# A change to a kernel

A Trainium2 kernel in Tile. Each change is traced through the code before it is run; then its result is given, and at the end why.

## The inputs

The reference program's inputs, by name, type and shape:

~~~text
L0_attn_u: float32 [8, 512, 256]
L0_attn_in_proj_w: float32 [1552, 256]
L0_attn_conv_w: float32 [1024, 1, 4]
L0_attn_conv_b: float32 [1024]
L0_attn_dt_bias: float32 [8]
L0_attn_A_log: float32 [8]
L0_attn_D: float32 [8]
L0_attn_fc_D_w: float32 [8, 512]
L0_attn_norm_w: float32 [512]
L0_attn_out_proj_w: float32 [256, 512]
L0_ffn_Wr: float32 [256, 8]
L0_ffn_br: float32 [8]
L0_ffn_W1: float32 [8, 256, 1024]
L0_ffn_b1: float32 [8, 1024]
L0_ffn_W2: float32 [8, 1024, 256]
L0_ffn_b2: float32 [8, 256]
L1_attn_Wq: float32 [256, 256]
L1_attn_Wk: float32 [256, 256]
L1_attn_Wv: float32 [256, 256]
L1_attn_Wo: float32 [256, 256]
L1_attn_W_down_kv: float32 [256, 64]
L1_attn_W_up_k: float32 [64, 256]
L1_attn_W_up_v: float32 [64, 256]
L1_ffn_router_w: float32 [8, 256]
L1_ffn_router_b: float32 [8]
L1_ffn_experts_inter: float32 [7, 256, 1024]
L1_ffn_experts_out: float32 [7, 1024, 256]
~~~

## The kernel

This version passes the check below. Parts that the changes do not touch are left out, as marked.

~~~python
from contextlib import ExitStack
import concourse.bass as bass
import concourse.tile as tile
from concourse import mybir
from concourse._compat import with_exitstack
from concourse.masks import make_identity
FP = mybir.dt.float32
I32 = mybir.dt.int32
AF = mybir.ActivationFunctionType
ALU = mybir.AluOpType
AX = mybir.AxisListType
PSUM = bass.MemoryType.PSUM
DRAM = bass.MemoryType.DRAM
P = 128
B, S, DM = 8, 512, 256
NT = B * S
NTILE = NT // P
TPB = S // P
KC = DM // P
EPS = 1e-5
DI, NH, HD, DS = 512, 8, 64, 128
HC = DI // P
NXBC = 8
NE, FF = 8, 1024
FC = FF // P
NBLK = (NT + NE * (P - 1)) // P
CAP = NT // NE
NE1 = NE - 1
NSLOT1 = NE1 * CAP
HALF = CAP // 2
AH, AD, DL = 16, 16, 64
VW = AH * (AD + 1) + 16
CLAMP = 10000.0
DECAY = 0.01 * 0.01
def bc(ap, axis, shape):
    return ap.unsqueeze(axis).to_broadcast(shape)
@with_exitstack
def tile_kernel(ctx: ExitStack, tc: tile.TileContext, t, out: bass.AP):
    nc = tc.nc
    V, A, G, T, Y = nc.vector, nc.scalar, nc.gpsimd, nc.tensor, nc.sync
    const = ctx.enter_context(tc.tile_pool(name="const", bufs=1))
    res = ctx.enter_context(tc.tile_pool(name="res", bufs=1))
    dram = ctx.enter_context(tc.tile_pool(name="dram", bufs=1, space=DRAM))
    def ctile(name, shape, dtype=FP, pool=None):
        return (pool or const).tile(shape, dtype, name=name, tag=name)
    def load(name, shape, pool=None):
        w = ctile("w_" + name, shape, pool=pool)
        Y.dma_start(out=w, in_=t[name])
        return w
    ident = ctile("ident", [P, P])
    make_identity(nc, ident)
    ones = ctile("ones", [P, P])
    G.memset(ones, 1.0)
    def triangle(name, op, cm, step):
        m = ctile(name, [P, P])
        G.affine_select(out=m, in_=ones, pattern=[[step, P]], compare_op=op, fill=0.0, base=0, channel_multiplier=cm)
        return m
# ... lines 58 to 62 left out
    G.iota(pidx, pattern=[[0, 1]], base=0, channel_multiplier=1, allow_small_or_imprecise_dtypes=True)
    iota_e = ctile("iota_e", [P, NE])
    G.iota(iota_e, pattern=[[1, NE]], base=-NE, channel_multiplier=0, allow_small_or_imprecise_dtypes=True)
    iota_t = ctile("iota_t", [P, NTILE])
    G.iota(iota_t, pattern=[[P, NTILE]], base=0, channel_multiplier=0, allow_small_or_imprecise_dtypes=True)
    iota_b = ctile("iota_b", [P, NBLK])
    G.iota(iota_b, pattern=[[1, NBLK]], base=0, channel_multiplier=0, allow_small_or_imprecise_dtypes=True)
    zero = ctile("zero", [P, DM])
    G.memset(zero, 0.0)
    x_sb = res.tile([P, NTILE, DM], FP, name="x_sb", tag="x_sb")
    xnT = res.tile([P, KC, NT], FP, name="xnT", tag="xnT")
    xd0 = dram.tile([NBLK * P, DM], FP, name="xd0", tag="xd0")
    yd0 = dram.tile([NBLK * P, DM], FP, name="yd0", tag="yd0")
    xd1 = dram.tile([NSLOT1, DM], FP, name="xd1", tag="xd1")
    yd1 = dram.tile([NSLOT1 + 1, DM], FP, name="yd1", tag="yd1")
    for b in range(B):
# ... lines 79 to 81 left out
        )
    def clear(dst, rows):
        n = rows // P
        A.dma_start(out=dst.rearrange("(p r) d -> p r d", p=P), in_=bc(zero, 1, [P, n, DM]))
    clear(xd0, NBLK * P)
    clear(xd1, NSLOT1)
    A.dma_start(out=yd1[NSLOT1 : NSLOT1 + 1, :], in_=zero[0:1, :])
    def norm_and_project(xn, w_proj, n_proj, proj, pool, psum):
        for b in range(B):
            mv = pool.tile([P, TPB, 2], FP, name="mv", tag="mv")
            for c in range(TPB):
                st = pool.tile([P, 6], FP, name="st", tag="st", bufs=4)
                V.bn_stats(st, x_sb[:, b * TPB + c, :])
                V.bn_aggr(mv[:, c, :], st)
            ve = pool.tile([P, TPB], FP, name="ve", tag="ve")
# ... lines 97 to 103 left out
            for k in range(KC):
                tp = psum.tile([P, S], FP, name="tp", tag="tp", bufs=3)
# ... lines 106 to 108 left out
            pp = psum.tile([P, TPB, n_proj], FP, name="pp", tag="pp", bufs=2)
# ... lines 110 to 116 left out
    def rsqrt(pool, v, shape):
        sq = pool.tile(shape, FP, name="rq_s", tag="rq_s")
        A.activation(sq, v, AF.Sqrt)
        r = pool.tile(shape, FP, name="rq_r", tag="rq_r")
        V.reciprocal(r, sq)
        h = pool.tile(shape, FP, name="rq_h", tag="rq_h")
        V.tensor_tensor(h, r, r, ALU.mult)
        V.tensor_tensor(h, h, v, ALU.mult)
        V.tensor_scalar(h, h, -0.5, 1.5, ALU.mult, ALU.add)
        V.tensor_tensor(r, r, h, ALU.mult)
        return r
    E3 = [P, NTILE, NE]
    def softmax_experts(pool, logits, bias):
        pr = pool.tile(E3, FP, name="pr", tag="pr")
        V.tensor_tensor(pr, logits, bc(bias, 1, E3), ALU.add)
        m = pool.tile([P, NTILE], FP, name="sm_m", tag="sm_m")
        V.tensor_reduce(m, pr, AX.X, ALU.max)
        V.tensor_tensor(pr, pr, bc(m, 2, E3), ALU.subtract)
        A.activation(pr, pr, AF.Exp)
        V.tensor_reduce(m, pr, AX.X, ALU.add)
        V.reciprocal(m, m)
        V.tensor_tensor(pr, pr, bc(m, 2, E3), ALU.mult)
        return pr
    def first_max(pool, pr, tag):
        m = pool.tile([P, NTILE], FP, name="fm_m" + tag, tag="fm_m" + tag)
        V.tensor_reduce(m, pr, AX.X, ALU.max)
        oh = pool.tile(E3, FP, name="fm_o" + tag, tag="fm_o" + tag)
        V.tensor_tensor(oh, pr, bc(m, 2, E3), ALU.is_equal)
        V.tensor_tensor(oh, oh, bc(iota_e, 1, E3), ALU.mult)
        i = pool.tile([P, NTILE], FP, name="fm_i" + tag, tag="fm_i" + tag)
        V.tensor_reduce(i, oh, AX.X, ALU.min)
        V.tensor_tensor(oh, bc(i, 2, E3), bc(iota_e, 1, E3), ALU.is_equal)
        return m, oh
    def ranks(pool, psum, mask):
        flat = mask.rearrange("p t e -> p (t e)")
        pre = psum.tile([P, NTILE * NE], FP, name="pre", tag="pp", bufs=2)
        T.matmul(pre, row_lt, flat, start=True, stop=True)
        tot = psum.tile([P, NTILE * NE], FP, name="tot", tag="pp", bufs=2)
        T.matmul(tot, ones, flat, start=True, stop=True)
        total = pool.tile(E3, FP, name="rk_t", tag="rk_t")
# ... lines 157 to 159 left out
        while sh < NTILE:
            nxt = pool.tile(E3, FP, name="rk_c", tag="rk_c", bufs=2)
# ... lines 162 to 165 left out
        rank = pool.tile(E3, FP, name="rk_r", tag="rk_r")
        V.tensor_tensor(rank, cum, total, ALU.subtract)
        V.tensor_tensor(rank, rank, pre.rearrange("p (t e) -> p t e", e=NE), ALU.add)
        n = pool.tile([P, NE], FP, name="rk_n", tag="rk_n")
        V.tensor_copy(n, cum[:, NTILE - 1, :])
        return rank, n
    def slots_of(pool, oh, where, tag):
        pick = pool.tile(E3, FP, name="so_p", tag="so_p")
        V.tensor_tensor(pick, oh, where, ALU.mult)
        s = pool.tile([P, NTILE], FP, name="so_s" + tag, tag="so_s" + tag)
        V.tensor_reduce(s, pick, AX.X, ALU.add)
        return s
    l0 = ctx.enter_context(ExitStack())
    l0c = l0.enter_context(tc.tile_pool(name="l0c", bufs=1))
# ... lines 180 to 194 left out
    sel = l0c.tile([NH, HC, P], FP, name="sel", tag="sel")
# ... lines 196 to 204 left out
    dt = l0c.tile(D3, FP, name="dt", tag="dt")
    da = l0c.tile(D3, FP, name="da", tag="da")
    gate = l0c.tile([P, NTILE], FP, name="gate", tag="gate")
    slot0 = l0c.tile([P, NTILE], I32, name="slot0", tag="slot0")
    w_idx = l0c.tile([P, NBLK], I32, name="w_idx", tag="w_idx")
    blk_oh = l0c.tile([NE, NBLK], FP, name="blk_oh", tag="blk_oh")
    xs = ctx.enter_context(ExitStack())
    xn = xs.enter_context(tc.tile_pool(name="x0", bufs=1, side="right")).tile(
        [P, NTILE, DM], FP, name="xn0", tag="xn0"
    )
    with tc.tile_pool(name="r0", bufs=2) as pool, tc.tile_pool(name="r0b", bufs=1) as big, tc.tile_pool(
        name="r0p", bufs=2, space=PSUM
    ) as psum:
        proj = big.tile([P, NTILE, 2 * NH + NE], FP, name="proj0", tag="proj0")
# ... lines 219 to 223 left out
        over = big.tile([P, NE, NTILE], FP, name="over", tag="over")
        V.tensor_tensor(over, bc(n, 2, [P, NE, NTILE]), bc(iota_t, 1, [P, NE, NTILE]), ALU.is_gt)
        nb = big.tile([P, NE], FP, name="nb", tag="nb")
        V.tensor_reduce(nb, over, AX.X, ALU.add)
        end = big.tile([P, NE], FP, name="end", tag="end")
# ... lines 229 to 231 left out
        first = big.tile([P, NE], FP, name="first", tag="first")
# ... lines 233 to 237 left out
        past = big.tile(B3, FP, name="past", tag="past")
        V.tensor_tensor(past, bc(end[:, : NE - 1], 1, B3), bc(iota_b, 2, B3), ALU.is_le)
        be = big.tile([P, NBLK], FP, name="be", tag="be")
# ... lines 241 to 249 left out
        v = big.tile(D3, FP, name="sp_v", tag="sp_v")
        V.tensor_tensor(v, proj[:, :, : 2 * NH], bc(dt_bias, 1, D3), ALU.add)
        u = big.tile(D3, FP, name="sp_u", tag="sp_u")
        A.activation(u, v, AF.Abs)
        A.activation(u, u, AF.Exp, scale=-1.0)
        z = big.tile(D3, FP, name="sp_z", tag="sp_z")
# ... lines 256 to 258 left out
        z2 = big.tile(D3, FP, name="sp_z2", tag="sp_z2")
# ... lines 260 to 262 left out
        f2 = "p t e -> p (t e)"
# ... lines 264 to 269 left out
        ea = big.tile([P, 2 * NH], FP, name="ea", tag="ea")
# ... lines 271 to 273 left out
    with tc.tile_pool(name="m1", bufs=1) as p1, tc.tile_pool(name="m2", bufs=2) as p2, tc.tile_pool(
        name="mp", bufs=1, space=PSUM
    ) as psum, ExitStack() as es:
        def bank(name, shape):
            return psum.tile(shape, FP, name=name, tag="bank", bufs=4)
        def banks(name, shape):
            return psum.tile(shape, FP, name=name, tag="banks", bufs=2)
        def expert_block(j):
            xd = e2.tile([P, DM], FP, name="xd", tag="xd")
            Y.dma_start(out=xd, in_=xd0[j * P : (j + 1) * P, :])
            gat = dict(in_offset=bass.IndirectOffsetOnAxis(ap=w_idx[:, j : j + 1], axis=0), out_offset=None)
            w1 = e2.tile([P, KC * FF], FP, name="w1", tag="w1")
            G.indirect_dma_start(out=w1, in_=t["w1"], bounds_check=NE * P - 1, oob_is_err=False, **gat)
            w2 = e1.tile([P, FC * DM], FP, name="w2", tag="w2")
            G.indirect_dma_start(out=w2, in_=t["w2"], bounds_check=NE * P - 1, oob_is_err=False, **gat)
            b1 = e2.tile([P, FC], FP, name="b1", tag="b1")
            G.indirect_dma_start(out=b1, in_=t["b1"], bounds_check=NE * P - 1, oob_is_err=False, **gat)
            ohb = e2.tile([NE, P], FP, name="ohb", tag="ohb")
# ... lines 292 to 295 left out
            xdT = e2.tile([P, DM], FP, name="xdT", tag="xdT")
            A.copy(xdT, tp)
            hp = banks("h_ps", [P, FC, P])
            hT = e1.tile([P, FC, P], FP, name="hT", tag="hT")
# ... lines 300 to 314 left out
            yo = e2.tile([P, DM], FP, name="yo", tag="yo")
            A.copy(yo, yp)
            Y.dma_start(out=yd0[j * P : (j + 1) * P, :], in_=yo)
        def scan_chunk(c, d, b, xc, x_tok, b_tok, st, yT, step):
# ... lines 319 to 325 left out
            HP = [P, NH, HD]
            au = p1.tile(H3, FP, name="au", tag="au")
# ... lines 328 to 334 left out
            mt = p2.tile(H3, FP, name="mt", tag="mt")
# ... lines 336 to 338 left out
            cbm = p2.tile([P, P], FP, name="cbm", tag="cbm")
            V.tensor_tensor(cbm, cb, msk, ALU.mult)
            V.tensor_tensor(mt, mt, bc(cbm, 1, H3), ALU.mult)
            xdt = p2.tile([P, DI], FP, name="xdt", tag="xdt")
# ... lines 343 to 357 left out
            if not first:
                ar = p1.tile([P, NH, HD], FP, name="ar", tag="ar")
# ... lines 360 to 366 left out
                ex = p2.tile([P, HC, P], FP, name="ex", tag="ex")
# ... lines 368 to 373 left out
            if not last:
# ... lines 375 to 377 left out
                dec = p2.tile([P, 2, NH], FP, name="dec", tag="dec")
                A.activation(dec, dp, AF.Exp)
                xdd = p1.tile([P, DI], FP, name="xdd", tag="xdd")
# ... lines 381 to 392 left out
        def state_space(b):
            toks = slice(b * S, (b + 1) * S)
            zs = p1.tile([P, HC, S], FP, name="zs", tag="zs")
            xc = p1.tile([P, NXBC, S], FP, name="xc", tag="xc")
            for o in range(HC + NXBC):
# ... lines 398 to 406 left out
                cv = p2.tile([P, S], FP, name="cv", tag="cv")
# ... lines 408 to 413 left out
            x_tok = p1.tile([P, TPB, DI], FP, name="x_tok", tag="x_tok")
            b_tok = p1.tile([P, TPB, 2, P], FP, name="b_tok", tag="b_tok")
# ... lines 416 to 425 left out
            yT = p1.tile([P, HC, S], FP, name="yT", tag="yT")
# ... lines 427 to 429 left out
            fd = p1.tile([NH, S], FP, name="fd", tag="fd")
# ... lines 431 to 439 left out
            st = [p1.tile([P, DI], FP, name=f"st{d}", tag=f"st{d}") for d in range(2)]
# ... lines 441 to 452 left out
            ms = p2.tile([P, TPB], FP, name="ms", tag="ms")
# ... lines 454 to 461 left out
        done = 0
        for b in range(B):
            state_space(b)
            if b == 0:
                xs.close()
                e1 = es.enter_context(tc.tile_pool(name="e1", bufs=1, side="right"))
                e2 = es.enter_context(tc.tile_pool(name="e2", bufs=2, side="right"))
# ... lines 469 to 474 left out
            for i in range(NTILE - TPB if b == B - 1 else 0, NTILE if b == B - 1 else NTILE - TPB):
                yg = e2.tile([P, DM], FP, name="yg", tag="xd")
# ... lines 477 to 484 left out
    l1c = ctx.enter_context(tc.tile_pool(name="l1c", bufs=1))
    w_r = load("w_r", [P, KC, NE], l1c)
    rb = load("rb", [P, NE], l1c)
# ... lines 488 to 493 left out
    Y.dma_start(out=hv[:DL, :, :AD], in_=t["w_uv"])
    G.memset(hv[DL : DL + 1, :, AD : AD + 1], 1.0)
    NBAND = 2 * S - P
    band = l1c.tile([P, NBAND], FP, name="band", tag="band")
    G.iota(band, pattern=[[1, NBAND]], base=P - S, channel_multiplier=-1, allow_small_or_imprecise_dtypes=True)
    A.activation(band, band, AF.Abs)
    A.activation(band, band, AF.Exp, scale=-DECAY)
    slot1 = [l1c.tile([P, NTILE], I32, name=f"slot1{k}", tag=f"slot1{k}") for k in range(2)]
    wsel = [l1c.tile([P, NTILE], FP, name=f"wsel{k}", tag=f"wsel{k}") for k in range(2)]
    xn = xs.enter_context(tc.tile_pool(name="x1", bufs=1, side="right")).tile(
        [P, NTILE, DM], FP, name="xn1", tag="xn1"
    )
    with tc.tile_pool(name="r1", bufs=2) as pool, tc.tile_pool(name="r1b", bufs=1) as big, tc.tile_pool(
        name="r1p", bufs=2, space=PSUM
    ) as psum:
        proj = big.tile([P, NTILE, NE], FP, name="proj1", tag="proj1")
# ... lines 510 to 512 left out
        rest = big.tile(E3, FP, name="rest", tag="rest")
# ... lines 514 to 516 left out
        mask = big.tile(E3, FP, name="mask", tag="mask")
        for m, oh in ((m1, oh1), (m2, oh2)):
            pos = big.tile([P, NTILE], FP, name="pos", tag="pos")
# ... lines 520 to 522 left out
        rank, _ = ranks(big, psum, mask)
        noop = big.tile([P, NTILE], FP, name="noop", tag="noop")
        V.tensor_tensor(noop, pr[:, :, NE1], mask[:, :, NE1], ALU.mult)
        valid = big.tile(E3, FP, name="valid", tag="valid")
        V.tensor_scalar(valid, rank, float(CAP), None, ALU.is_lt)
        G.memset(valid[:, :, NE1 : NE1 + 1], 0.0)
        base = big.tile([P, NE], FP, name="base", tag="base")
        V.tensor_scalar(base, iota_e, float(CAP), float(NE * CAP - NSLOT1), ALU.mult, ALU.add)
        V.tensor_tensor(rank, rank, bc(base, 1, E3), ALU.add)
        for k, (m, oh) in enumerate(((m1, oh1), (m2, oh2))):
            V.tensor_tensor(oh, oh, valid, ALU.mult)
            sl = slots_of(big, oh, rank, "k")
            V.tensor_scalar(sl, sl, float(NSLOT1), None, ALU.add)
            V.tensor_copy(slot1[k], sl)
            V.tensor_copy(wsel[k], slots_of(big, oh, pr, "w"))
        for i in range(NTILE):
            xi = x_sb[:, i, :]
            V.scalar_tensor_tensor(xi, xn[:, i, :], noop[:, i : i + 1], xi, ALU.mult, ALU.add)
            for k in range(2):
                G.indirect_dma_start(
                    out=xd1, out_offset=bass.IndirectOffsetOnAxis(ap=slot1[k][:, i : i + 1], axis=0),
                    in_=xn[:, i, :], in_offset=None, bounds_check=NSLOT1 - 1, oob_is_err=False,
                )
    with tc.tile_pool(name="a1", bufs=1) as p1, tc.tile_pool(name="a2", bufs=2) as p2, tc.tile_pool(
        name="ap", bufs=1, space=PSUM
    ) as psum, ExitStack() as es:
        def bank(name, shape):
            return psum.tile(shape, FP, name=name, tag="bank", bufs=1)
        w_kv = p1.tile([P, KC, DL], FP, name="w_kv", tag="w_kv")
        w_kt = p2.tile([P, KC, DM], FP, name="w_kt", tag="qT", bufs=6)
        Y.dma_start(out=w_kt, in_=t["w_kt"])
        w_vt = p2.tile([P, KC, DM], FP, name="w_vt", tag="kT", bufs=6)
        Y.dma_start(out=w_vt, in_=t["w_vt"])
        w_dn = p1.tile([P, KC, DL], FP, name="w_dn", tag="w_dn")
        Y.dma_start(out=w_dn, in_=t["w_dn"])
        V.tensor_tensor(w_kt, w_kt, w_vt, ALU.add)
        for k in range(KC):
            wp = bank("wp", [P, DL])
            for o in range(KC):
                T.matmul(wp, w_kt[:, o, k * P : (k + 1) * P], w_dn[:, o, :], start=(o == 0), stop=(o == KC - 1))
            V.tensor_copy(w_kv[:, k, :], wp)
        def expert(e):
            w1 = e1.tile([P, KC, FF], FP, name="e_w1", tag="e_w1")
            Y.dma_start(out=w1, in_=t["ei"][e])
            w2 = e1.tile([P, FC, DM], FP, name="e_w2", tag="e_w2")
            Y.dma_start(out=w2, in_=t["eo"][e])
            for half in range(2):
                at = slice(e * CAP + half * HALF, e * CAP + (half + 1) * HALF)
                xd = e2.tile([P, 2, DM], FP, name="e_xd", tag="e_rows")
                Y.dma_start(out=xd, in_=xd1[at, :].rearrange("(c p) d -> p c d", p=P))
                xdT = e1.tile([P, KC, HALF], FP, name="e_xdT", tag="e_xdT")
                tp = bank("e_tp", [P, KC, HALF])
                for k in range(KC):
                    for c in range(2):
                        T.transpose(tp[:, k, c * P : (c + 1) * P], xd[:, c, k * P : (k + 1) * P], ident)
                A.copy(xdT, tp)
                yield
                hT = e1.tile([P, FC, HALF], FP, name="e_hT", tag="e_hT")
                for f in range(FC):
                    hp = bank("e_hp", [P, HALF])
                    for k in range(KC):
                        T.matmul(hp, w1[:, k, f * P : (f + 1) * P], xdT[:, k, :], start=(k == 0), stop=(k == KC - 1))
                    A.activation(hT[:, f, :], hp, AF.Relu)
                    yield
                yo = e2.tile([P, 2, DM], FP, name="e_yo", tag="e_rows")
                for c in range(2):
                    yp = bank("e_yp", [P, DM])
                    for f in range(FC):
                        T.matmul(yp, hT[:, f, c * P : (c + 1) * P], w2[:, f, :], start=(f == 0), stop=(f == FC - 1))
                        if f % 2 == 1 and f < FC - 1:
                            yield
                    A.copy(yo[:, c, :], yp)
                    yield
                Y.dma_start(out=yd1[at, :].rearrange("(c p) d -> p c d", p=P), in_=yo)
        def project(b, got):
            toks = slice(b * S, (b + 1) * S)
            lp = bank("lp", [DL, S])
            for k in range(KC):
                T.matmul(lp, w_kv[:, k, :], xnT[:, k, toks], start=(k == 0), stop=(k == KC - 1))
            lat = p1.tile([DL + 1, S], FP, name="lat", tag="lat")
            G.memset(lat[DL : DL + 1, :], 1.0)
            A.copy(lat[:DL, :], lp)
            yield
            for n in ("q", "k"):
                flat = p1.tile([P, KC, S], FP, name=n + "c", tag="qkc")
                for o in range(KC):
                    ps = bank(n + "p", [P, S])
                    if n == "q":
                        for k in range(KC):
                            T.matmul(
                                ps, w_q[:, k, o * P : (o + 1) * P], xnT[:, k, toks],
                                start=(k == 0), stop=(k == KC - 1),
                            )
                        A.mul(flat[:, o, :], ps, 1.0 / 16.0)
                    else:
                        T.matmul(ps, w_uk[:, o * P : (o + 1) * P], lat[:DL, :], start=True, stop=True)
                        A.copy(flat[:, o, :], ps)
                    yield
                rows = dram.tile([DM, S], FP, name=n + "d", tag=n + "d", bufs=2)
                Y.dma_start(out=rows.rearrange("(o p) s -> p o s", p=P), in_=flat)
                for g in range(4):
                    wide = p2.tile([P, S], FP, name=n + "T", tag=n + "T", bufs=6)
                    for i in range(4):
                        h = 4 * g + i
                        Y.dma_start(out=wide[32 * i : 32 * i + AD, :], in_=rows[h * AD : (h + 1) * AD, :])
                    got.append(wide)
            vt = p2.tile([P, TPB, VW], FP, name="vt", tag="vt")
            for c in range(TPB):
                vp = bank("vp", [P, VW])
                T.matmul(vp, lat[:, c * P : (c + 1) * P], w_uv, start=True, stop=True)
                A.copy(vt[:, c, :], vp)
                yield
            got.append(vt)
        def finish(b, oT):
            for c in range(TPB):
                fp = bank("fin", [P, DM])
                for j in range(KC):
                    T.matmul(fp, oT[:, j, c * P : (c + 1) * P], w_o[:, j, :], start=(j == 0), stop=(j == KC - 1))
                xi = x_sb[:, b * TPB + c, :]
                V.tensor_tensor(xi, xi, fp, ALU.add)
                yield
            finished.add(b)
            if b in combined:
                send(b)
        def send(b):
            for i in range(b * TPB, (b + 1) * TPB):
                Y.dma_start(out=out[i * P : (i + 1) * P, :], in_=x_sb[:, i, :])
        def combine(b):
            for i in range(b * TPB, (b + 1) * TPB):
                xi = x_sb[:, i, :]
                for k in range(2):
                    yg = e2.tile([P, DM], FP, name="yg1", tag="yg1")
                    G.indirect_dma_start(
                        out=yg, out_offset=None, in_=yd1,
                        in_offset=bass.IndirectOffsetOnAxis(ap=slot1[k][:, i : i + 1], axis=0),
                        bounds_check=NSLOT1, oob_is_err=False,
                    )
                    V.scalar_tensor_tensor(xi, yg, wsel[k][:, i : i + 1], xi, ALU.mult, ALU.add)
                yield
            combined.add(b)
            if b in finished:
                send(b)
        class Step:
            def __init__(self, b, g, c, inputs):
                self.b, self.g, self.c = b, g, c
                self.q, self.k, self.v = inputs[g], inputs[4 + g], inputs[8]
            def scores(self):
                cols = slice(self.c * P, (self.c + 1) * P)
                self.sp = [psum.tile([P, S], FP, name="s_ps", tag="s_ps", bufs=4) for _ in range(4)]
                for i in range(4):
                    r = slice(32 * i, 32 * i + AD)
                    T.matmul(self.sp[i], self.q[r, cols], self.k[r, :], start=True, stop=True)
            def softmax(self):
                at = S - P - self.c * P
                self.p = []
                for i in range(4):
                    s1 = p2.tile([P, S], FP, name="s1", tag="s1", bufs=8)
                    V.tensor_scalar(s1, self.sp[i], -CLAMP, CLAMP, ALU.max, ALU.min)
                    mx = p2.tile([P, 1], FP, name="mx", tag="mx", bufs=4)
                    V.tensor_tensor_reduce(
                        out=s1, in0=s1, in1=band[:, at : at + S], scale=1.0,
                        scalar=-3.0e38, op0=ALU.mult, op1=ALU.max, accum_out=mx,
                    )
                    ng = p2.tile([P, 1], FP, name="ng", tag="ng", bufs=4)
                    G.tensor_scalar(ng, mx, -1.0, None, ALU.mult)
                    A.activation(s1, s1, AF.Exp, bias=ng)
                    self.p.append(s1)
            def transpose(self, pT, heads):
                cc = self.c % 2
                for i in heads:
                    pp = psum.tile([P, TPB, P], FP, name="p_ps", tag="p_ps", bufs=2)
                    for k in range(TPB):
                        T.transpose(pp[:, k, :], self.p[i][:, k * P : (k + 1) * P], ident)
                    A.copy(pT[i][:, :, cc * P : (cc + 1) * P], pp)
            def values(self, pT, op, ks):
                half = self.c // 2
                for k in ks:
                    for i in range(4):
                        h = 4 * self.g + i
                        T.matmul(
                            op[32 * i : 32 * i + 32, half * 2 * P : (half + 1) * 2 * P],
                            self.v[:, k, h * (AD + 1) : h * (AD + 1) + 32], pT[i][:, k, :],
                            start=(k == 0), stop=(k == TPB - 1),
                        )
        def divide(g, op, od, rd, oT):
            os = p1.tile([P, S], FP, name="os", tag="os")
            V.tensor_copy(os, op)
            Y.dma_start(out=od[g].rearrange("i r s -> (i r) s"), in_=os)
            if g % 2 == 0:
                return
            j = g // 2
            sm = p2.tile([P, 32], FP, name="sm", tag="sm")
            for gg in range(2):
                Y.dma_start(out=oT[64 * gg : 64 * gg + 64, j, :], in_=od[2 * j + gg, :, :AD, :])
                Y.dma_start(
                    out=sm[64 * gg : 64 * gg + 64, :],
                    in_=od[2 * j + gg, :, AD, :].rearrange("i (p f) -> i p f", f=32),
                )
            V.reciprocal(sm, sm)
            Y.dma_start(out=rd[8 * j : 8 * j + 8, :].rearrange("h (p f) -> (h p) f", f=32), in_=sm)
            rb = p1.tile([P, S], FP, name="rb", tag="rb")
            Y.dma_start(out=rb, in_=bc(rd[8 * j : 8 * j + 8, :], 1, [8, AD, S]))
            G.tensor_tensor(oT[:, j, :], oT[:, j, :], rb, ALU.mult)
        got = []
        for _ in project(0, got):
            pass
        xs.close()
        e1 = es.enter_context(tc.tile_pool(name="f1", bufs=1, side="right"))
        e2 = es.enter_context(tc.tile_pool(name="f2", bufs=2, side="right"))
        with tc.manual_schedule(engines={mybir.EngineType.PE}):
            finished, combined = set(), set()
            urgent, idle, rows = [], [expert(e) for e in range(NE1)], [combine(b) for b in range(B)]
            def fill(n=1):
                for _ in range(n):
                    while queue := urgent or idle:
                        try:
                            next(queue[0])
                            break
                        except StopIteration:
                            queue.pop(0)
            def gather():
                try:
                    next(rows[0])
                except StopIteration:
                    rows.pop(0)
            steps = [(b, g, c) for b in range(B) for g in range(4) for c in range(TPB)]
            step = Step(*steps[0], got)
            step.scores()
            step.softmax()
            behind = None
            coming = []
            for n, (b, g, c) in enumerate(steps):
                if g == 0 and c == 0:
                    od = dram.tile([4, 4, 32, S], FP, name="od", tag="od", bufs=2)
                    rd = dram.tile([AH, S], FP, name="rd", tag="rd", bufs=2)
                    oT = p1.tile([P, KC, S], FP, name="oT", tag="oT")
                if g == 1 and c == 0 and b + 1 < B:
                    coming = []
                    urgent.append(project(b + 1, coming))
                if c == 0:
                    op = psum.tile([P, S], FP, name="o_ps", tag="o_ps", bufs=1)
                if c % 2 == 0:
                    pT = [p2.tile([P, TPB, 2 * P], FP, name="pT", tag="pT", bufs=7) for _ in range(4)]
                last = n + 1 == len(steps)
                if not last:
                    if steps[n + 1][1:] == (0, 0):
                        while urgent:
                            fill()
                        got = coming
                    ahead = Step(*steps[n + 1], got)
                    ahead.scores()
                    ahead.softmax()
                begun = n >= 6
                if begun:
                    fill(2)
                if behind:
                    behind(range(2) if c % 2 == 0 else range(2, 4))
                    if c % 2 == 1:
                        behind = None
                if begun:
                    fill()
                step.transpose(pT, (0, 1))
                if begun:
                    fill()
                step.transpose(pT, (2, 3))
                if c % 2 == 1:
                    def behind(ks, step=step, pT=pT, op=op, oT=oT, od=od, rd=rd):
                        step.values(pT, op, ks)
                        if ks[-1] == TPB - 1 and step.c == TPB - 1:
                            divide(step.g, op, od, rd, oT)
                            if step.g == 3:
                                urgent.append(finish(step.b, oT))
                    if last:
                        behind(range(4))
                if not last:
                    step = ahead
                if not idle and rows:
                    gather()
            while urgent or idle:
                fill()
            while rows:
                gather()
def layout(i):
    import numpy as np
    def rows(w):
        return w.reshape(-1, P, w.shape[-1]).transpose(1, 0, 2)
    def cols(v):
        return v.reshape(-1, P).T
    def every(v):
        return np.tile(v[None, :], (P, 1))
    w_in = i["L0_attn_in_proj_w"].T
    n_in = w_in.shape[1] - 2 * NH
    a = {
        "u": i["L0_attn_u"].reshape(NT, DM),
        "w_in": rows(w_in[:, :n_in]),
        "w_small": rows(np.concatenate([w_in[:, n_in:], i["L0_ffn_Wr"]], axis=1)),
        "w_out": rows(i["L0_attn_out_proj_w"].T),
        "norm_w": cols(i["L0_attn_norm_w"]),
        "conv_w": rows(i["L0_attn_conv_w"].reshape(-1, 4)),
        "conv_b": cols(i["L0_attn_conv_b"]),
        "d_rep": cols(np.repeat(i["L0_attn_D"], HD)),
        "d_col": i["L0_attn_D"].reshape(NH, 1),
        "fcd": rows(i["L0_attn_fc_D_w"].T),
        "dt_bias": every(np.tile(i["L0_attn_dt_bias"], 2)),
        "a_log": every(np.tile(i["L0_attn_A_log"], 2)),
        "br": every(i["L0_ffn_br"]),
        "b2": i["L0_ffn_b2"],
        "w1": i["L0_ffn_W1"].reshape(NE, KC, P, FF).transpose(0, 2, 1, 3).reshape(NE * P, KC * FF),
        "w2": i["L0_ffn_W2"].reshape(NE, FC, P, DM).transpose(0, 2, 1, 3).reshape(NE * P, FC * DM),
        "b1": i["L0_ffn_b1"].reshape(NE, FC, P).transpose(0, 2, 1).reshape(NE * P, FC),
        "w_r": rows(i["L1_ffn_router_w"].T),
        "rb": every(i["L1_ffn_router_b"]),
        "w_q": rows(i["L1_attn_Wq"]),
        "w_kt": rows(i["L1_attn_Wk"].T),
        "w_vt": rows(i["L1_attn_Wv"].T),
        "w_o": rows(i["L1_attn_Wo"]),
        "w_dn": rows(i["L1_attn_W_down_kv"]),
        "w_uk": i["L1_attn_W_up_k"],
        "w_uv": i["L1_attn_W_up_v"].reshape(DL, AH, AD),
        "ei": i["L1_ffn_experts_inter"].reshape(NE1, KC, P, FF).transpose(0, 2, 1, 3),
        "eo": i["L1_ffn_experts_out"].reshape(NE1, FC, P, DM).transpose(0, 2, 1, 3),
    }
    return {k: np.ascontiguousarray(v) for k, v in a.items()}
def build(arrays):
    import concourse.bacc as bacc
    nc = bacc.Bacc("TRN2", target_bir_lowering=False, num_devices=1)
    t = {
        k: nc.dram_tensor(f"in_{k}_dram", v.shape, mybir.dt.from_np(v.dtype), kind="ExternalInput").ap()
        for k, v in arrays.items()
    }
    out = nc.dram_tensor("out_0_dram", (NT, DM), FP, kind="ExternalOutput").ap()
    with tile.TileContext(nc) as tc:
        tile_kernel(tc, t, out)
    return nc
def kernel(**inputs):
    import numpy as np
    from concourse.bass_utils import run_bass_kernel_spmd
    arrays = layout({k: np.asarray(v) for k, v in inputs.items()})
    nc = build(arrays)
    r = run_bass_kernel_spmd(nc, [{f"in_{k}_dram": v for k, v in arrays.items()}], core_ids=[0])
    return r.results[0]["out_0_dram"].reshape(B, S, DM)
~~~

## The check

Each version is built for the chip and then run in the instruction-level simulator with its race detector on. The run must end, and the outputs must be finite and agree with the reference within bounds. A version can fail by a data race, a semaphore race, a deadlock, NaN or inf, wrong values, a read of memory that it has not written, or a refusal by the build. The simulator fills memory that was never written with NaN and refuses most reads of bytes that still belong to an earlier tile. Tile gives a tile its slot at its first write; tiles of one tag take their slots in the order in which the code first writes them, while other ready work may be reordered; a deadlock over slots is found when the kernel is built. The race detector takes semaphore waits and drains, with what follows from them, as order. Queue order serves between TensorE's matmuls and transposes, except in the row-tile case below; on another engine it does not order a compute instruction's write after an earlier compute instruction's read, whatever the distance. It also counts as data races, when nothing orders them, two engines on one PSUM bank and 32-partition quadrant, reads included; two matmuls from different row tiles of one tiling mode into one bank and quadrant; and two Pool instructions in which different Q7 cores both read or both write the same 16 partitions, the cores being counted from each operand's start partition. A wait on an engine's compute instruction covers its earlier compute instructions. Most reads of SBUF or PSUM bytes last written under another tensor's name are refused, padding included.

## Change 1, to the kernel above

~~~diff
--- before.py
+++ after.py
@@ -561,39 +561,54 @@
             for o in range(KC):
                 T.matmul(wp, w_kt[:, o, k * P : (k + 1) * P], w_dn[:, o, :], start=(o == 0), stop=(o == KC - 1))
             V.tensor_copy(w_kv[:, k, :], wp)
-        def expert(e):
+        def expert_rows(e, half):
+            at = slice(e * CAP + half * HALF, e * CAP + (half + 1) * HALF)
+            xd = e2.tile([P, 2, DM], FP, name="e_xd", tag="e_rows")
+            Y.dma_start(out=xd, in_=xd1[at, :].rearrange("(c p) d -> p c d", p=P))
+            return xd
+        def expert_w1(e):
             w1 = e1.tile([P, KC, FF], FP, name="e_w1", tag="e_w1")
             Y.dma_start(out=w1, in_=t["ei"][e])
-            w2 = e1.tile([P, FC, DM], FP, name="e_w2", tag="e_w2")
-            Y.dma_start(out=w2, in_=t["eo"][e])
-            for half in range(2):
-                at = slice(e * CAP + half * HALF, e * CAP + (half + 1) * HALF)
-                xd = e2.tile([P, 2, DM], FP, name="e_xd", tag="e_rows")
-                Y.dma_start(out=xd, in_=xd1[at, :].rearrange("(c p) d -> p c d", p=P))
-                xdT = e1.tile([P, KC, HALF], FP, name="e_xdT", tag="e_xdT")
-                tp = bank("e_tp", [P, KC, HALF])
-                for k in range(KC):
+            return w1
+        def experts():
+            w1, xd = expert_w1(0), expert_rows(0, 0)
+            for e in range(NE1):
+                w2 = e1.tile([P, FC, DM], FP, name="e_w2", tag="e_w2")
+                Y.dma_start(out=w2, in_=t["eo"][e])
+                for half in range(2):
+                    at = slice(e * CAP + half * HALF, e * CAP + (half + 1) * HALF)
+                    xdT = e1.tile([P, KC, HALF], FP, name="e_xdT", tag="e_xdT")
+                    tp = bank("e_tp", [P, KC, HALF])
+                    for k in range(KC):
+                        for c in range(2):
+                            T.transpose(tp[:, k, c * P : (c + 1) * P], xd[:, c, k * P : (k + 1) * P], ident)
+                    A.copy(xdT, tp)
+                    yield
+                    hT = e1.tile([P, FC, HALF], FP, name="e_hT", tag="e_hT")
+                    for f in range(FC):
+                        hp = bank("e_hp", [P, HALF])
+                        for k in range(KC):
+                            T.matmul(
+                                hp, w1[:, k, f * P : (f + 1) * P], xdT[:, k, :], start=(k == 0), stop=(k == KC - 1)
+                            )
+                        A.activation(hT[:, f, :], hp, AF.Relu)
+                        yield
+                    if half == 0:
+                        xd = expert_rows(e, 1)
+                    elif e + 1 < NE1:
+                        w1, xd = expert_w1(e + 1), expert_rows(e + 1, 0)
+                    yo = e2.tile([P, 2, DM], FP, name="e_yo", tag="e_rows")
                     for c in range(2):
-                        T.transpose(tp[:, k, c * P : (c + 1) * P], xd[:, c, k * P : (k + 1) * P], ident)
-                A.copy(xdT, tp)
-                yield
-                hT = e1.tile([P, FC, HALF], FP, name="e_hT", tag="e_hT")
-                for f in range(FC):
-                    hp = bank("e_hp", [P, HALF])
-                    for k in range(KC):
-                        T.matmul(hp, w1[:, k, f * P : (f + 1) * P], xdT[:, k, :], start=(k == 0), stop=(k == KC - 1))
-                    A.activation(hT[:, f, :], hp, AF.Relu)
-                    yield
-                yo = e2.tile([P, 2, DM], FP, name="e_yo", tag="e_rows")
-                for c in range(2):
-                    yp = bank("e_yp", [P, DM])
-                    for f in range(FC):
-                        T.matmul(yp, hT[:, f, c * P : (c + 1) * P], w2[:, f, :], start=(f == 0), stop=(f == FC - 1))
-                        if f % 2 == 1 and f < FC - 1:
-                            yield
-                    A.copy(yo[:, c, :], yp)
-                    yield
-                Y.dma_start(out=yd1[at, :].rearrange("(c p) d -> p c d", p=P), in_=yo)
+                        yp = bank("e_yp", [P, DM])
+                        for f in range(FC):
+                            T.matmul(
+                                yp, hT[:, f, c * P : (c + 1) * P], w2[:, f, :], start=(f == 0), stop=(f == FC - 1)
+                            )
+                            if f % 2 == 1 and f < FC - 1:
+                                yield True
+                        A.copy(yo[:, c, :], yp)
+                        yield
+                    Y.dma_start(out=yd1[at, :].rearrange("(c p) d -> p c d", p=P), in_=yo)
         def project(b, got):
             toks = slice(b * S, (b + 1) * S)
             lp = bank("lp", [DL, S])
@@ -638,8 +653,10 @@
                 fp = bank("fin", [P, DM])
                 for j in range(KC):
                     T.matmul(fp, oT[:, j, c * P : (c + 1) * P], w_o[:, j, :], start=(j == 0), stop=(j == KC - 1))
+                fo = e2.tile([P, DM], FP, name="fo", tag="row1", bufs=4)
+                A.copy(fo, fp)
                 xi = x_sb[:, b * TPB + c, :]
-                V.tensor_tensor(xi, xi, fp, ALU.add)
+                G.tensor_tensor(xi, xi, fo, ALU.add)
                 yield
             finished.add(b)
             if b in combined:
@@ -647,46 +664,56 @@
         def send(b):
             for i in range(b * TPB, (b + 1) * TPB):
                 Y.dma_start(out=out[i * P : (i + 1) * P, :], in_=x_sb[:, i, :])
-        def combine(b):
-            for i in range(b * TPB, (b + 1) * TPB):
-                xi = x_sb[:, i, :]
+        def combine():
+            held = []
+            for i in range(NTILE):
+                held.append((i, [e2.tile([P, DM], FP, name="yg1", tag="row1", bufs=4) for _ in range(2)]))
                 for k in range(2):
-                    yg = e2.tile([P, DM], FP, name="yg1", tag="yg1")
                     G.indirect_dma_start(
-                        out=yg, out_offset=None, in_=yd1,
+                        out=held[-1][1][k], out_offset=None, in_=yd1,
                         in_offset=bass.IndirectOffsetOnAxis(ap=slot1[k][:, i : i + 1], axis=0),
                         bounds_check=NSLOT1, oob_is_err=False,
                     )
-                    V.scalar_tensor_tensor(xi, yg, wsel[k][:, i : i + 1], xi, ALU.mult, ALU.add)
                 yield
-            combined.add(b)
-            if b in finished:
-                send(b)
+                if i:
+                    add(*held.pop(0))
+            add(*held.pop(0))
+        def add(i, yg):
+            xi = x_sb[:, i, :]
+            for k in range(2):
+                V.scalar_tensor_tensor(xi, yg[k], wsel[k][:, i : i + 1], xi, ALU.mult, ALU.add)
+            b = i // TPB
+            if i % TPB == TPB - 1:
+                combined.add(b)
+                if b in finished:
+                    send(b)
         class Step:
             def __init__(self, b, g, c, inputs):
                 self.b, self.g, self.c = b, g, c
                 self.q, self.k, self.v = inputs[g], inputs[4 + g], inputs[8]
             def scores(self):
                 cols = slice(self.c * P, (self.c + 1) * P)
-                self.sp = [psum.tile([P, S], FP, name="s_ps", tag="s_ps", bufs=4) for _ in range(4)]
+                at = S - P - self.c * P
+                sp = [psum.tile([P, S], FP, name="s_ps", tag="s_ps", bufs=4) for _ in range(4)]
                 for i in range(4):
                     r = slice(32 * i, 32 * i + AD)
-                    T.matmul(self.sp[i], self.q[r, cols], self.k[r, :], start=True, stop=True)
-            def softmax(self):
-                at = S - P - self.c * P
-                self.p = []
+                    T.matmul(sp[i], self.q[r, cols], self.k[r, :], start=True, stop=True)
+                self.p = [p2.tile([P, S], FP, name="s1", tag="s1", bufs=12) for _ in range(4)]
+                self.ng = []
                 for i in range(4):
-                    s1 = p2.tile([P, S], FP, name="s1", tag="s1", bufs=8)
-                    V.tensor_scalar(s1, self.sp[i], -CLAMP, CLAMP, ALU.max, ALU.min)
-                    mx = p2.tile([P, 1], FP, name="mx", tag="mx", bufs=4)
+                    V.tensor_scalar(self.p[i], sp[i], -CLAMP, CLAMP, ALU.max, ALU.min)
+                for i in range(4):
+                    mx = p2.tile([P, 1], FP, name="mx", tag="mx", bufs=12)
                     V.tensor_tensor_reduce(
-                        out=s1, in0=s1, in1=band[:, at : at + S], scale=1.0,
+                        out=self.p[i], in0=self.p[i], in1=band[:, at : at + S], scale=1.0,
                         scalar=-3.0e38, op0=ALU.mult, op1=ALU.max, accum_out=mx,
                     )
-                    ng = p2.tile([P, 1], FP, name="ng", tag="ng", bufs=4)
+                    ng = p2.tile([P, 1], FP, name="ng", tag="ng", bufs=12)
                     G.tensor_scalar(ng, mx, -1.0, None, ALU.mult)
-                    A.activation(s1, s1, AF.Exp, bias=ng)
-                    self.p.append(s1)
+                    self.ng.append(ng)
+            def exps(self, heads):
+                for i in heads:
+                    A.activation(self.p[i], self.p[i], AF.Exp, bias=self.ng[i])
             def transpose(self, pT, heads):
                 cc = self.c % 2
                 for i in heads:
@@ -694,9 +721,9 @@
                     for k in range(TPB):
                         T.transpose(pp[:, k, :], self.p[i][:, k * P : (k + 1) * P], ident)
                     A.copy(pT[i][:, :, cc * P : (cc + 1) * P], pp)
-            def values(self, pT, op, ks):
+            def values(self, pT, op):
                 half = self.c // 2
-                for k in ks:
+                for k in range(TPB):
                     for i in range(4):
                         h = 4 * self.g + i
                         T.matmul(
@@ -704,13 +731,17 @@
                             self.v[:, k, h * (AD + 1) : h * (AD + 1) + 32], pT[i][:, k, :],
                             start=(k == 0), stop=(k == TPB - 1),
                         )
-        def divide(g, op, od, rd, oT):
-            os = p1.tile([P, S], FP, name="os", tag="os")
-            V.tensor_copy(os, op)
+        def divide(b, g, op, od, rd, held):
+            os = p1.tile([P, S], FP, name="os", tag="row", bufs=2)
+            A.copy(os, op)
             Y.dma_start(out=od[g].rearrange("i r s -> (i r) s"), in_=os)
+            yield
             if g % 2 == 0:
                 return
             j = g // 2
+            if j == 0:
+                held.append(p1.tile([P, KC, S], FP, name="oT", tag="oT"))
+            oT = held[0]
             sm = p2.tile([P, 32], FP, name="sm", tag="sm")
             for gg in range(2):
                 Y.dma_start(out=oT[64 * gg : 64 * gg + 64, j, :], in_=od[2 * j + gg, :, :AD, :])
@@ -718,90 +749,99 @@
                     out=sm[64 * gg : 64 * gg + 64, :],
                     in_=od[2 * j + gg, :, AD, :].rearrange("i (p f) -> i p f", f=32),
                 )
+            yield
             V.reciprocal(sm, sm)
             Y.dma_start(out=rd[8 * j : 8 * j + 8, :].rearrange("h (p f) -> (h p) f", f=32), in_=sm)
-            rb = p1.tile([P, S], FP, name="rb", tag="rb")
+            rb = p1.tile([P, S], FP, name="rb", tag="row", bufs=2)
             Y.dma_start(out=rb, in_=bc(rd[8 * j : 8 * j + 8, :], 1, [8, AD, S]))
+            yield
+            yield
             G.tensor_tensor(oT[:, j, :], oT[:, j, :], rb, ALU.mult)
+            yield
+            if g == 3:
+                urgent.insert(0, finish(b, oT))
         got = []
         for _ in project(0, got):
             pass
         xs.close()
         e1 = es.enter_context(tc.tile_pool(name="f1", bufs=1, side="right"))
         e2 = es.enter_context(tc.tile_pool(name="f2", bufs=2, side="right"))
-        with tc.manual_schedule(engines={mybir.EngineType.PE}):
+        ENG = mybir.EngineType
+        with tc.manual_schedule(engines={ENG.PE, ENG.DVE, ENG.Activation, ENG.Pool, ENG.SP}):
             finished, combined = set(), set()
-            urgent, idle, rows = [], [expert(e) for e in range(NE1)], [combine(b) for b in range(B)]
-            def fill(n=1):
-                for _ in range(n):
-                    while queue := urgent or idle:
-                        try:
-                            next(queue[0])
-                            break
-                        except StopIteration:
-                            queue.pop(0)
-            def gather():
-                try:
-                    next(rows[0])
-                except StopIteration:
-                    rows.pop(0)
+            urgent, idle, chains = [], [experts()], []
+            rows = combine()
+            half_done = []
+            def fill():
+                while queue := half_done or urgent or idle:
+                    try:
+                        if next(queue[0]):
+                            half_done[:] = queue[:1]
+                        else:
+                            half_done.clear()
+                        return True
+                    except StopIteration:
+                        queue.pop(0)
+                return False
             steps = [(b, g, c) for b in range(B) for g in range(4) for c in range(TPB)]
-            step = Step(*steps[0], got)
-            step.scores()
-            step.softmax()
-            behind = None
-            coming = []
-            for n, (b, g, c) in enumerate(steps):
-                if g == 0 and c == 0:
-                    od = dram.tile([4, 4, 32, S], FP, name="od", tag="od", bufs=2)
-                    rd = dram.tile([AH, S], FP, name="rd", tag="rd", bufs=2)
-                    oT = p1.tile([P, KC, S], FP, name="oT", tag="oT")
-                if g == 1 and c == 0 and b + 1 < B:
-                    coming = []
-                    urgent.append(project(b + 1, coming))
-                if c == 0:
-                    op = psum.tile([P, S], FP, name="o_ps", tag="o_ps", bufs=1)
-                if c % 2 == 0:
-                    pT = [p2.tile([P, TPB, 2 * P], FP, name="pT", tag="pT", bufs=7) for _ in range(4)]
-                last = n + 1 == len(steps)
-                if not last:
-                    if steps[n + 1][1:] == (0, 0):
-                        while urgent:
-                            fill()
-                        got = coming
-                    ahead = Step(*steps[n + 1], got)
-                    ahead.scores()
-                    ahead.softmax()
+            N = len(steps)
+            done = []
+            pT, op, pair = {}, {}, None
+            inputs = {0: got}
+            for n in range(N + 3):
+                if n < N:
+                    b, g, c = steps[n]
+                    if (g, c) == (2, 0) and b + 1 < B:
+                        inputs[b + 1] = []
+                        urgent.append(project(b + 1, inputs[b + 1]))
+                    if (g, c) == (0, 0):
+                        od = dram.tile([4, 4, 32, S], FP, name="od", tag="od", bufs=2)
+                        rd = dram.tile([AH, S], FP, name="rd", tag="rd", bufs=2)
+                        scratch = (od, rd, [])
+                    now = Step(b, g, c, inputs[b])
+                    now.scratch = scratch
+                    done.append(now)
+                    now.scores()
+                for chain in list(chains):
+                    if next(chain, "end") == "end":
+                        chains.remove(chain)
                 begun = n >= 6
                 if begun:
-                    fill(2)
-                if behind:
-                    behind(range(2) if c % 2 == 0 else range(2, 4))
-                    if c % 2 == 1:
-                        behind = None
+                    fill()
+                if 1 <= n <= N:
+                    done[n - 1].exps((0, 1))
+                m = n - 2
+                if m >= 0 and m % 2 == 0 and m >= 2:
+                    s = done[m - 1]
+                    if s.c == 1:
+                        s_op = psum.tile([P, S], FP, name="o_ps", tag="o_ps", bufs=1)
+                    s.values(s_pT, s_op)
+                    if s.c == TPB - 1:
+                        chains.append(divide(s.b, s.g, s_op, *s.scratch))
+                        next(chains[-1])
+                if 0 <= m < N:
+                    if m % 2 == 0:
+                        s_pT = [p2.tile([P, TPB, 2 * P], FP, name="pT", tag="pT", bufs=5) for _ in range(4)]
+                    done[m].transpose(s_pT, (0, 1))
                 if begun:
                     fill()
-                step.transpose(pT, (0, 1))
+                if 1 <= n <= N:
+                    done[n - 1].exps((2,))
+                if 0 <= m < N:
+                    done[m].transpose(s_pT, (2, 3))
+                if 1 <= n <= N:
+                    done[n - 1].exps((3,))
                 if begun:
-                    fill()
-                step.transpose(pT, (2, 3))
-                if c % 2 == 1:
-                    def behind(ks, step=step, pT=pT, op=op, oT=oT, od=od, rd=rd):
-                        step.values(pT, op, ks)
-                        if ks[-1] == TPB - 1 and step.c == TPB - 1:
-                            divide(step.g, op, od, rd, oT)
-                            if step.g == 3:
-                                urgent.append(finish(step.b, oT))
-                    if last:
-                        behind(range(4))
-                if not last:
-                    step = ahead
-                if not idle and rows:
-                    gather()
-            while urgent or idle:
-                fill()
-            while rows:
-                gather()
+                    if not fill():
+                        next(rows, None)
+                    if n % 2 and not fill():
+                        next(rows, None)
+            while fill() or chains:
+                for chain in list(chains):
+                    if next(chain, "end") == "end":
+                        chains.remove(chain)
+            for _ in rows:
+                pass
 def layout(i):
     import numpy as np
     def rows(w):
~~~

### Trace

1. The diff, hunk by hunk.
 - `expert` becomes one generator `experts`. It loads `w1` and `xd` ahead (tags `e_w1`, `e_rows`) and yields True while `yp` is open.
 - `finish` copies PSUM to a new tile `fo` (tag `row1`, bufs=4) on ScalarE, and adds on Pool.
 - `combine` spans all 32 rows, with `yg1` also in tag `row1` and the adds one call late.
 - `scores` absorbs clamp and max. `s1`, `mx` and `ng` get 12 slots; `exps` is separate.
 - `values` runs all k at once. `divide` becomes a generator, with `os` and `rb` in tag `row` (2) and `oT` allocated inside.
 - The driver uses `manual_schedule` for PE, DVE, Activation, Pool and SP. It has a new `fill`, a chain list, iterations 0 to 130, and `pT` bufs=5.

2. With all five engines in code order, an instruction can wait on later code only through a slot: a tile's first write needs a slot whose holder has an access further on. Each tag is tested for that.

3. `experts`. `e_rows` has 2 slots. After the hT loop the old `xd` has been transposed, the next `xd` is written, then `yo`: two live. `yo` goes out by DMA before the next load. `w1` of e+1 is written after the last `hp` matmul of e; `w2`, `xdT` and `hT` are each rewritten after their last reader in code. No excess here.

4. Tag `bank` has one slot. Can another generator ask for it while `yp` is partly summed? `yield True` sets `half_done[:] = queue[:1]`, and the next fill starts with `half_done`. It clears on the plain yield after `A.copy(yo[:, c, :], yp)`. Chains and `combine` use no bank. Closed.

5. PSUM: `s_ps` 4, `p_ps` 2 (4·128·4 = 2048 bytes each), `o_ps` 1 and `bank` 1 make 8 banks. The next `o_ps` is first written at `s.c == 1`, after `A.copy(os, op)` ran on `next(chains[-1])`. Good.

6. `s1`: iteration n writes step n, exponentiates n-1 and transposes n-2; step n-3 was transposed in iteration n-1. Three steps times four is 12, which fits. `mx` and `ng` fit likewise. `pT`: the old four are read by `s.values(s_pT, s_op)` before the new four are written, so 5 suffice.

7. Is `inputs[b+1]` full at (b+1, 0, 0)? `project` has 1+4+4 = 9 yields and appends `vt` on the tenth call. Eight iterations from (2,0) give 28 fills, so yes. Its `qT` tiles: six slots, four of b live, and g0 and g1 are finished by (2,0). Good.

8. Chains: for g=3 of batch b the last step is 16b+15. Its values run with m = 16b+16, that is n = 16b+18, with the first `next` there. Then n+1 issues the od reads, n+2 the reciprocal and `rb`, n+3 is empty, n+4 the multiply, and n+5 does `urgent.insert(0, finish(b, oT))`. So `finish(5)` enters at n = 103, before that iteration's fills. `oT` of the next batch is first written about n = 16(b+1)+11, after `finish`. Good.

9. Tag `row1`, four slots. The first `next(rows)` gathers row 0 into two tiles. The second skips `if i:` for i=0 and gathers row 1: four tiles live. The third adds row 0, then gathers row 2: four again. So from the second call on, every rest point holds all four slots, and the releasing `add` comes only in the next call. Does a `finish` fall between?

10. When do rows begin? Fills from n=6: three in an even iteration, four in an odd one. Work with yields before n=103:
 - experts 7·2·(1+8+8) = 238;
 - projects for b=1..6: 54;
 - finishes 0..4: 20.
 The sum is 312. Iterations 6..94 hold 45 even and 44 odd: 135+176 = 311 calls. At n=95 the first fill takes unit 312, and the later ones return False.

11. Rows then run: n=95 takes rows 0 and 1, n=96 row 2, n=97 rows 3 and 4, n=98 row 5, n=99 rows 6 and 7, n=100 row 8, n=101 rows 9 and 10, n=102 row 11. At rest `held` is rows 10 and 11, four live tiles of `row1`.

12. n=103: `finish(5)` is in `urgent`; all four fills return True, so no row call is made. The first fill emits the `fin` matmul and `A.copy(fo, fp)`, the first write of `fo`. No slot is free.

13. Can VectorE reach the add of row 10 anyway? At n=104 `(g, c) == (2, 0)` appends `project(7)`. Its nine yields take three fills at 104, four at 105 and two at 106, so the next row call comes at 106. Ahead of it in VectorE's order stand the clamps of steps 104, 105 and 106, each needing score matmuls.

14. PE: the second fill of n=103 issues the next `fin` matmul, which needs the single `bank` slot, released only by `A.copy(fo, fp)`. PE stops there, ahead of `scores()` of step 104. ScalarE stops at the copy. VectorE stops at the clamp of 104, and the add of row 10 stays behind it. The cycle is fo slot → row 10 add → clamp 104 → scores 104 → bank → fo copy.

15. Would a shift in the count save it? `finish(6)` enters at n=119, again with rows in progress (about row 30), so four slots are held there too. In the tail, an order where VectorE goes straight to the add could survive, but the loop case comes earlier.

16. Remaining places. `G.tensor_tensor(xi, xi, fo, ALU.add)` has only SBUF operands, legal since the Trainium skill's PSUM page bars Pool from PSUM only, and `fp` is read by ScalarE. `fo` is fully written by the copy. Space: `s1` +8 KiB, `pT` −8 KiB, `row1` +2 KiB, scalars small; the total cannot be formed. The unprinted lines of `state_space` and `scan_chunk` do not touch this loop.

17. Forecast: the four slots of `row1`, all held by the delayed gathers when `finish(5)` writes `fo`, close a wait cycle fixed by the code order of the manually scheduled engines. It is met on every schedule, when the slots are assigned at build. No race or value fault outranks it.

Verdict before the run: it deadlocks (chance of passing: 5 in 100).

### Result

The version deadlocked.

~~~text
DeadlockException: Deadlock detected!
Tile fo_17755 (needed by I-17756, InstTensorCopy from kernel.py::657) is waiting for a slot of tag 'row1' of pool 'f2' (bufs=4); all of that tag's slots are held by yg1_17618, yg1_17619, yg1_17712, yg1_17713.
Tile fin_17772 (needed by I-17773, InstMatmult from kernel.py::655) is waiting for a slot of tag 'bank' of pool 'ap' (bufs=1); all of that tag's slots are held by fin_17752.
If the tiles on a line above must be live at the same time, raise bufs= for their tag or give some of them another tag.
  line 901, in kernel: nc = build(arrays)
  line 894, in build: with tile.TileContext(nc) as tc:
~~~

## Trying a fix

Step 12 found it: `fo_17755` lacks a `row1` slot because `yg1_17618`, `yg1_17619`, `yg1_17712` and `yg1_17713` hold all four; step 14 gives `fin_17772` waiting for `fin_17752` in `bank`. `fo` needs a slot freed by earlier code; pool `p1`'s tag `row` supplies one without new space.

~~~diff
--- before.py
+++ after.py
@@ -654,5 +654,5 @@
                 for j in range(KC):
                     T.matmul(fp, oT[:, j, c * P : (c + 1) * P], w_o[:, j, :], start=(j == 0), stop=(j == KC - 1))
-                fo = e2.tile([P, DM], FP, name="fo", tag="row1", bufs=4)
+                fo = p1.tile([P, DM], FP, name="fo", tag="row", bufs=2)
                 A.copy(fo, fp)
                 xi = x_sb[:, b * TPB + c, :]
~~~

At rest `row` holds at most one live `rb`; `os` is released by the DMA emitted beside it, and `fo` by the Pool add beside its copy. Two slots suffice, and `row1` keeps four for two gathered rows. `fo` takes 1 KiB of a 2 KiB slot, so space stays the same. The main risk is a race or value fault that the deadlock hid; the order of the chains and the slot counts of the other tags hold on a recount. Chance of passing: 85 in 100.

The patched version passed the check.

The pass confirms the build, simulator and race detector for the whole patched change, not on a chip and not hunk by hunk. The patch cures the fault for the check and adds no space. In exchange `fo` shares two slots with `os` and `rb`. An `fo` may have to wait for the Pool add of the `fo` two before it or for the DMA of an `os`, and `os` and `rb` may wait for an `fo`. No step of `finish` falls while an `rb` is live: `finish` enters after the multiply that reads `rb`, and the next batch's `rb` is loaded after its last `fo`. The delayed adds and the two gathered rows in `row1` stay.

## Why change 1 failed

The deciding rule comes from the text of the check and the code: a tile gets its slot at its first write, and under `manual_schedule` for all five engines the access that frees the slot must not wait for that write, either itself or through an instruction ahead of it on its engine. Before the change, `finish` added straight from `fp` without a copy tile, and `combine` gathered and added within one call, in a tag of its own, so no `yg1` was held at a yield.

On a chip. The build stops while the instructions are being ordered, so no program exists and nothing reaches a chip.

The trace in hindsight. Steps 9 to 14 decided it, and their counts hold on a recount. The message confirms both waits and the four `yg1` holders, though not the iteration. The pass of the patched version settles, for the build and simulator, the slot doubts closed in steps 3 to 8 and the space sum that step 16 could not form. Step 15's second meeting and its remark on the tail are not run. No deciding step rested on left-out lines.

To carry over. When a generator is made to hold tiles across yields and another generator shares their tag under a fixed engine order, count the slots held at each yield and check whether the release comes later in code than the other's first write. A later release deadlocks when it, or an instruction ahead of it on its engine, waits in turn for that write; otherwise it only delays the write.
